# A change to a kernel

A Trainium2 kernel in raw Bass. Each change is traced through the code before it is run; then its result is given, and at the end why.

## The inputs

From the reference program:

~~~python
kernel_name = 'mk_seq_preln_d1_jaxref_r8_60f580'
_drawn_inputs = setup_inputs
def setup_inputs(seed: int=0):
    np.random.seed(seed)
    _w = jnp.asarray
    def _L0_attn_setup():
        import jax, jax.numpy as jnp
        import numpy as np
        DIM = 128
        H = 16
        HD = DIM // H
        BS = 64
        SPARSITY = 0.95
        SCALE = HD ** (-0.5)
        key = jax.random.key(seed)
        k1, k2, k3 = jax.random.split(key, 3)
        B, N = (2, 256)
        x = jax.random.normal(k1, (B, N, DIM), jnp.float32)
        qkv_w = jax.random.normal(k2, (3 * DIM, DIM), jnp.float32) * DIM ** (-0.5)
        proj_w = jax.random.normal(k3, (DIM, DIM), jnp.float32) * DIM ** (-0.5)
        proj_b = jnp.zeros((DIM,), jnp.float32)
        return {'x': x, 'qkv_w': qkv_w, 'proj_w': proj_w, 'proj_b': proj_b}
    _L0_attn_in = _L0_attn_setup()
    def _L0_ffn_setup():
        import jax, jax.numpy as jnp
        import numpy as np
        B, S, D, H, E, K = (4, 256, 128, 512, 4, 2)
        key = jax.random.key(seed)
        ks = jax.random.split(key, 7)
        s1 = 1.0 / np.sqrt(D)
        s2 = 1.0 / np.sqrt(H)
        return {'x': jax.random.normal(ks[0], (B, S, D), jnp.float32), 'w1': jax.random.uniform(ks[1], (E, D, H), jnp.float32, -s1, s1), 'b1': jax.random.uniform(ks[2], (E, H), jnp.float32, -s1, s1), 'w2': jax.random.uniform(ks[3], (E, H, D), jnp.float32, -s2, s2), 'b2': jax.random.uniform(ks[4], (E, D), jnp.float32, -s2, s2), 'wr': jax.random.uniform(ks[5], (D, E), jnp.float32, -s1, s1), 'br': jax.random.uniform(ks[6], (E,), jnp.float32, -s1, s1)}
    _L0_ffn_in = _L0_ffn_setup()
    _d = {'L0_attn_x': _L0_attn_in['x'], 'L0_attn_qkv_w': _L0_attn_in['qkv_w'], 'L0_attn_proj_w': _L0_attn_in['proj_w'], 'L0_attn_proj_b': _L0_attn_in['proj_b'], 'L0_ffn_w1': _L0_ffn_in['w1'], 'L0_ffn_b1': _L0_ffn_in['b1'], 'L0_ffn_w2': _L0_ffn_in['w2'], 'L0_ffn_b2': _L0_ffn_in['b2'], 'L0_ffn_wr': _L0_ffn_in['wr'], 'L0_ffn_br': _L0_ffn_in['br']}
    _x0 = _d['L0_attn_x']
    _d['L0_attn_x'] = jax.random.normal(jax.random.fold_in(jax.random.key(seed), 1), (16, 512, 128), dtype=_x0.dtype)
    del _x0
    return _d
def setup_inputs(seed=0):
    import zlib
    import numpy as np
    out = dict(_drawn_inputs(seed))
    spreads = {'L0_attn_proj_b': (0.0, 0.1)}
    factors = {}
    for name, (base, spread) in spreads.items():
        noise = np.random.default_rng([zlib.crc32(name.encode()), seed]).standard_normal(out[name].shape)
        drawn = base * np.exp(spread * noise) if base else spread * noise
        out[name] = jnp.asarray(drawn.astype(out[name].dtype))
    for name, factor in factors.items():
        out[name] = (out[name] * factor).astype(out[name].dtype)
    return out
~~~

## The kernel

This version passes the check below. Parts that the changes do not touch are left out, as marked.

~~~python
from contextlib import ExitStack
import numpy as np
import concourse.bass as bass
from concourse import mybir
F32 = mybir.dt.float32
F32R = mybir.dt.float32r
BF16 = mybir.dt.bfloat16
U32 = mybir.dt.uint32
U16 = mybir.dt.uint16
ALU = mybir.AluOpType
ACT = mybir.ActivationFunctionType
AXX = mybir.AxisListType.X
# ... lines 13 to 16 left out
BS = 64
M = N // BS
# ... lines 19 to 27 left out
KEYS = 2 * BS
PLANES = 3
KP = HQ * HD * PLANES
LOW, HIGH, VALUE = range(3)
# ... lines 32 to 39 left out
        self.full, self.free, self.at = full, free, {}
    def next(self, *use):
        self.at[use] = len(self.at) + 1
# ... lines 43 to 49 left out
def layer(nc, x, wqkv_t, wproj_t, proj_b, w1, b1_t, w2, b2, wr, br, ident, head_sum,
          head_one, block_rank, row_mine, row_base, expert_before, expert_rows, own_block, head_mask,
          query_rows, key_rows, out):
    with ExitStack() as ctx:
# ... lines 54 to 57 left out
        def sem(name):
            return ctx.enter_context(nc.semaphore(name))
# ... lines 60 to 90 left out
        qhi, qlo = qpair[:, 0, :], qpair[:, 1, :]
        qdiag = [sb(f"qdiag{i}", [KP, QUADS, HQ, N // 2], F32R) for i in range(2)]
        stage = sb("stage", [P, M, 3, BS], F32R)
        keys = [sb(f"keys{i}", [KP, M, QUADS, KEYS], F32R) for i in range(2)]
        vals = [sb(f"vals{i}", [P, M, KEYS]) for i in range(2)]
        qsum = sb("qsum", [P, M])
        ksum = sb("ksum", [P, M])
# ... lines 98 to 105 left out
        index = [sb(f"index{i}", [P, 1], U32) for i in range(2)]
# ... lines 107 to 118 left out
        mv2 = sb("mv2", [P, T, 2])
        veps2 = sb("veps2", [P, T])
        rstd2 = sb("rstd2", [P, T])
# ... lines 122 to 126 left out
        level, before = sb("level", [P, T, E, E]), sb("before", [P, T, E, E])
# ... lines 128 to 151 left out
        qtab = [nc.dram_tensor(f"q_table{i}", [P * PLANES, N], F32, kind="Internal").ap() for i in range(2)]
        constant = nc.dram_tensor("constant", [E, D], F32, kind="Internal").ap()
        s_ps = [ps(f"s_ps{i}", [P, 2 * N]) for i in range(2)]
        o_ps = ps("o_ps", [P, HQ, P])
# ... lines 156 to 166 stand in the diff
        bank_a, bank_v, bank_y = (Bank(sem(f"{n}_full"), sem(f"{n}_free")) for n in "avy")
        banks = {"a": (bank_a, a_ps), "v": (bank_v, v_ps), "y": (bank_y, y_ps)}
        dve_set, bias_hidden, bias_mask, experts_added, w1_copied, w1_split = (
            sem(n) for n in ("dve_set", "bias_hidden", "bias_mask", "experts_added", "w1_copied", "w1_split"))
        constant_out = sem("constant_out")
        mean_done, rstd_done, xpb_done, xn_done, xnhi_done = (
            sem(n) for n in ("mean_done", "rstd_done", "xpb_done", "xn_done", "xnhi_done"))
        veps_done, qk_done, index_done = (sem(n) for n in ("veps_done", "qk_done", "index_done"))
        q_zeroed = [sem(f"q_zeroed{g}") for g in range(2)]
        q_placed = [sem(f"q_placed{g}") for g in range(2)]
        scored, blockmaxed, shifted, exped, weighted_done = (
            sem(n) for n in ("scored", "blockmaxed", "shifted", "exped", "weighted_done"))
        o_copied, o_turned, att_done, k_high = sem("o_copied"), sem("o_turned"), sem("att_done"), sem("k_high")
        mean2_done, rstd2_done, xn2_done, split_hi, split_lo = (
            sem(n) for n in ("mean2_done", "rstd2_done", "xn2_done", "split_hi", "split_lo"))
        logits_less, gexp_done, up_full, gelued = (
            sem(n) for n in ("logits_less", "gexp_done", "up_full", "gelued"))
        gate_done, gates_out, summed = sem("gate_done"), sem("gates_out"), sem("summed")
        gate_in = [sem(f"gate_in{i}") for i in range(NG)]
        dve_step, tie_most, tie_turned = sem("dve_step"), sem("tie_most"), sem("tie_turned")
# ... lines 187 to 193 left out
        def times(b, ring):
            return b // ring + 1
        first = [(idn, ident), (wqkv, wqkv_t), (projb, proj_b)]
        second = [(hsum, head_sum), (rank, block_rank), (mine_of, row_mine), (rbase, row_base), (wproj, wproj_t),
                  (hone[0:HH].bitcast(U16), head_one), (hone[P // 2:P // 2 + HH].bitcast(U16), head_one)]
        heavy = [(w1_landing, w1.rearrange("e d h -> d e h")), (w2s, w2.rearrange("e (c p) d -> p (e c) d", p=P))]
        third = [(b1s, b1_t), (b2s, b2),
                 (earlier, expert_before), (erows, expert_rows),
# ... lines 202 to 208 stand in the diff
            return dram[:, :].rearrange("(n q) (d t s) -> t (q d) n s", q=HQ, d=HD, s=BS)[plane]
        def channels_of(dram):
            return dram[:, :].rearrange("(n h) (d c) -> (h d) n c", n=M, d=HD)
        def values_of(dram):
            return dram[:, :].rearrange("(n h) (d t s) -> t (h d) n s", n=M, d=HD, s=BS)[VALUE]
        def heads_of(ap):
            return ap.rearrange("p (h o) -> p h o", o=1)
        def block_ap(ap):
            return ap.rearrange("p (m s) -> p m s", s=BS)
        def bank_of(*use):
            return next(of for of, _ in banks.values() if use in of.at)
        def home_of(*use):
            return next(place for place in banks.values() if use in place[0].at)
        def pair_at(u):
            return divmod(u // 2, T)
        def tensor(pe):
# ... lines 225 to 238 left out
            def project(b, part, bank="a"):
                of, dst = banks[bank]
                was, part_of = of.next(part, b), slice("qkv".index(part) * D, ("qkv".index(part) + 1) * D)
                if bank != "a":
                    pe.wait_ge(bank_a.free, bank_a.at["xnT", b])
                if was:
                    pe.wait_ge(of.free, was)
                exact(dst[:], wqkvhi[:, part_of], wqkvlo[:, part_of], xnhi[:], xnlo[:]).then_inc(of.full, 1)
# ... lines 247 to 252 left out
            def scores(b, m):
# ... lines 254 to 256 left out
                if m == 0:
                    pe.wait_ge(own_k_in[j], STACKED * times(b, 2))
                if m % HALF == 0:
                    pe.wait_ge(sel_k_in[j][m // HALF], STACKED * times(b, 2))
# ... lines 261 to 264 left out
                for g in range(QUADS):
                    queries = qdiag[m // HALF][:, g, :, m % HALF * BS:(m % HALF + 1) * BS]
                    ins = pe.matmul(s_ps[i][:, g * HQ * BS:(g + 1) * HQ * BS].rearrange("p (h s) -> p h s", s=BS), keys[j][:, m, g, :],
# ... lines 268 to 270 left out
            def values(b, m):
                of, dst = banks["y" if b < 2 else "v"]
                was = of.next("values", b, m)
# ... lines 274 to 280 stand in the diff
                was = bank_v.next("max", b, m)
                pe.wait_ge(blockmaxed, 2 * (b * M + m) + 2)
                pe.wait_ge(bank_v.free, was)
                for k in range(2):
                    ins = pe.transpose(v_ps[:, k * P // 2:(k + 1) * P // 2].bitcast(BF16), rmax[m % 2][:, k, :], idn16[:])
                ins.then_inc(bank_v.full, 1)
            def shift(b, m):
                i = m % 2
                pe.wait_ge(bank_v.free, bank_v.at["max", b, m])
                for h in range(HH):
                    for half in range(2):
                        r = slice(half * P // 2, (half + 1) * P // 2)
                        ins = pe.matmul(s_ps[i][:, half * N + h * BS:half * N + (h + 1) * BS], hone[r, h, :], nmax[i][r, :],
                                        start=False, stop=True, skip_group_check=True)
                ins.then_inc(shifted, 1)
            def weighted(b, m):
# ... lines 297 to 299 left out
                pe.wait_ge(of.free, of.at["values", b, m])
# ... lines 301 to 372 left out
            def c_gates(b):
# ... lines 374 to 376 left out
                pe.transpose(a_ps[0:E * T, 0:P], gate[:].rearrange("p e t -> p (e t)"), idn[:]).then_inc(bank_a.full, 1)
            def c_turn(b, bank="y"):
# ... lines 379 to 381 left out
                pe.wait_ge(summed, (E - 1) * (b + 1))
                for k in range(T):
                    ins = pe.transpose(dst[:, k * P:(k + 1) * P], yT[:, k * P:(k + 1) * P], idn[:])
# ... lines 385 to 391 stand in the diff
                    ins = pe.matmul(y_ps[0:E, 0:D], g1m[:, k // C, k % C, :], w2s[:, k, :], start=(k == 0), stop=(k == UPS - 1))
                ins.then_inc(bank_y.full, 1)
            def bias_sum():
                was = bank_y.next("bias_sum", 0)
                pe.wait_ge(bank_y.free, was)
                pe.wait_ge(dve_set, ONES4)
                pe.matmul(y_ps[0:E, 0:D], ones4[:], cexp, start=True, stop=True).then_inc(bank_y.full, 1)
            def bias_columns():
                pe.wait_ge(bank_y.free, bank_y.next("bias_columns", 0))
                pe.wait_ge(experts_added, 1)
                pe.transpose(y_ps[:, 0:E], mexp, idn[0:E, 0:E]).then_inc(bank_y.full, 1)
            def keep_busy(times):
                pe.wait_ge(sel_out[0], 16)
                pe.wait_ge(bank_y.free, len(bank_y.at))
                for _ in range(times):
                    pe.matmul(y_ps[:, 0:3 * D], wqkvhi[:, 0:D], wqkvhi[:], start=True, stop=True)
            def begin(b):
                scores(b, 0)
                if b >= 1:
                    values(b, 0)
            def early(b):
                for m in range(M):
# ... lines 414 to 417 left out
                    if m + 1 < M and u >= 1:
                        values(b, m + 1)
                    shift(b, m)
                    if u == 0:
                        values(b, m)
                        values(b, m + 1)
                    if u >= 4 and u % 2 == 0:
                        o_columns(*pair_at(u - 4), "y")
                    if u >= 5 and u % 2:
                        o_project(*pair_at(u - 5), "y")
                    if u >= 3 and u % 2:
# ... lines 429 to 437 stand in the diff
                    if b == 1 and m == 6:
                        c_route(0, range(T))
                weighted(b, M - 1)
            pe.wait_ge(weights_in, FIRST)
            a_columns(0)
            pe.wait_ge(dve_set, WQKV_LO)
            project(0, "k", "y")
            project(0, "v", "v")
            project(0, "q")
            pe.wait_ge(attention_in, SECOND)
            a_products(0)
            a_columns(1)
            project(1, "k", "y")
            project(1, "v", "v")
            project(1, "q")
            a_products(1)
            a_columns(2)
# ... lines 455 to 460 stand in the diff
            for k in range(UPS):
                c_up(0, k)
                if k == 0:
# ... lines 464 to 559 left out
            pe.transpose(a_ps[0:1, 0:P], tiemax[:], idn[:]).then_inc(tie_turned, 1)
        def vector(v):
            steps = 0
            def step(ins):
                nonlocal steps
                steps += 1
                ins.then_inc(dve_step, 1)
                return steps
            def mean(src, stat, into, done):
                for k in range(T):
                    ins = v.bn_stats(stat[:, k, :], src[:, k, :])
                v.wait_ge(dve_step, step(ins))
# ... lines 572 to 574 left out
            def rows(src, m_v, rs, dst, done):
                for k in range(T):
                    ins = v.tensor_scalar(dst[:, k, :], src[:, k, :], m_v[:, k, 0:1], rs[:, k:k + 1], ALU.subtract, ALU.mult)
                ins.then_inc(done, 1)
            def a_stats(b):
                v.wait_ge(x_in[b % NX], 16 * times(b, NX))
# ... lines 581 to 586 left out
            def a_columns(b):
                v.wait_ge(xnhi_done, b + 1)
                v.tensor_tensor(xnlo[:], a_ps[:], xnhi[:].bitcast(F32), ALU.subtract).then_inc(bank_a.free, 1)
            def a_q_sum(b):
                v.wait_ge(bank_a.full, bank_a.at["q", b])
                return step(v.tensor_reduce(qsum[:], block_ap(a_ps[:]), AXX, ALU.add))
            def a_q_parts(b):
                if b >= 1:
# ... lines 595 to 600 stand in the diff
                total = step(v.tensor_reduce(ksum[:], kview, AXX, ALU.add))
                v.tensor_tensor(stage[:, :, 0, :], kview, stage[:, :, 1, :].bitcast(F32), ALU.subtract).then_inc(bank_a.free, 1)
                return total
            def a_k(b, bank="a"):
                of, src = banks[bank]
                kview = block_ap(src[:])
# ... lines 607 to 609 left out
                v.tensor_copy(stage[:, :, 1, :], kview).then_inc(k_high, 1)
                total = step(v.tensor_reduce(ksum[:], kview, AXX, ALU.add))
                v.wait_ge(k_high, b + 1)
                v.tensor_tensor(stage[:, :, 0, :], kview, stage[:, :, 1, :].bitcast(F32), ALU.subtract).then_inc(of.free, 1)
                return total
            def a_qk(total):
                v.wait_ge(dve_step, total)
                v.tensor_tensor(qk[:], heads_of(qsum[:]).broadcast_to([P, M, M]),
                                ksum[:].rearrange("p (o n) -> p o n", o=1).broadcast_to([P, M, M]),
                                ALU.mult).then_inc(qk_done, 1)
            def a_select(b):
# ... lines 621 to 625 left out
                v.wait_ge(dve_step, step(v.tensor_reduce(cown[:], crow[:].rearrange("p m n -> p n m"), AXX, ALU.add)))
                v.wait_ge(dve_step, step(v.tensor_reduce(ctop[:], cown[:], AXX, ALU.max)))
                v.wait_ge(dve_step, step(v.tensor_tensor(cties[:], cown[:], ctop[:].broadcast_to([P, M]), ALU.is_ge)))
                tied = step(v.tensor_reduce(ties[:, b:b + 1], cties[:], AXX, ALU.add))
                v.wait_ge(dve_step, step(v.tensor_tensor(crank[:], cties[:], rank[:], ALU.mult)))
                v.wait_ge(dve_step, step(v.tensor_reduce(cbest[:], crank[:], AXX, ALU.max)))
                if b >= 2:
                    v.wait_ge(gathered, 16 * (b - 1))
                v.tensor_scalar(index[j][:], cbest[:], -float(H), rbase[:], ALU.mult, ALU.add).then_inc(index_done, 1)
                return tied
            def block_max(b, m):
                u = b * M + m
                for half in range(2):
                    v.wait_ge(scored, 2 * u + 1 + half)
                    if half == 0 and u >= 2:
                        v.wait_ge(bank_v.full, bank_v.at["max", (u - 2) // M, (u - 2) % M])
# ... lines 642 to 644 left out
            def row_max(b, m):
                u = b * M + m
                v.wait_ge(bank_v.full, bank_v.at["max", b, m])
                if u >= 2:
                    v.wait_ge(shifted, u - 1)
                v.tensor_reduce(nmax[m % 2][:].rearrange("h (b c) -> h b c", b=2),
                                v_ps[:, 0:P].bitcast(BF16).rearrange("h (b g c) -> h b c g", b=2, g=4), AXX, ALU.max,
                                negate=True).then_inc(bank_v.free, 1)
            def o_rows(b, pair):
                n, src = b * T + pair, o_ps[:].rearrange("p a c -> p (a c)")
                if n < EARLY:
                    of, src = home_of("rows", b, pair)
# ... lines 657 to 660 left out
                v.wait_ge(dve_step, step(v.reciprocal(heads_of(rden[:]), heads[:, :, HD:HD + 1])))
                if n >= 1:
                    was = ("att", (n - 1) // T, (n - 1) % T)
                    v.wait_ge(bank_of(*was).full, bank_of(*was).at[was])
                v.tensor_tensor(att[:], heads[:, :, 0:HD], heads_of(rden[:]).broadcast_to([P, H, HD]),
                                ALU.mult).then_inc(of.free if n < EARLY else att_done, 1)
            def o_project(b, pair):
                of, src = home_of("proj", b, pair)
                v.wait_ge(of.full, of.at["proj", b, pair])
                if pair == 0:
                    v.wait_ge(xpb_done, b + 1)
                    if b >= N2:
                        v.wait_ge(out_done[b % N2], 16 * times(b - N2, N2))
# ... lines 674 to 679 left out
            def c_rows(b):
                v.wait_ge(rstd2_done, b + 1)
# ... lines 682 to 693 left out
            def c_logits(b):
# ... lines 695 to 701 left out
                v.tensor_tensor(gexp[:], logit[:], lmax[:].rearrange("p (t o) -> p t o", o=1).broadcast_to([P, T, E]),
                                ALU.subtract).then_inc(logits_less, 1)
# ... lines 704 to 706 left out
                v.wait_ge(dve_step, step(v.tensor_tensor(before[:], before[:], level[:], ALU.max)))
                return step(v.tensor_reduce(beats[:], before[:], AXX, ALU.add))
            def c_gates(b, ranked):
                v.wait_ge(dve_step, ranked)
                v.wait_ge(gexp_done, b + 1)
                v.wait_ge(dve_step, step(v.scalar_tensor_tensor(gexp[:], beats[:], 2.0, gexp[:], ALU.is_lt, ALU.mult)))
                v.wait_ge(dve_step, step(v.tensor_reduce(gsum[:], gexp[:], AXX, ALU.add)))
                v.wait_ge(dve_step, step(v.reciprocal(gsum[:], gsum[:])))
# ... lines 715 to 718 left out
            def c_gates_turned(b):
# ... lines 720 to 722 left out
                v.tensor_copy(gateT[:], a_ps[0:E * T, 0:P]).then_inc(bank_a.free, 1)
            def c_gated(b, e):
                of, i = bank_of("down", b, e), (E * b + e) % NG
                src = next(s for bank, s in banks.values() if bank is of)
                v.wait_ge(of.full, of.at["down", b, e])
                v.wait_ge(gate_in[i], 16 * times(E * b + e, NG))
                if b == 0 and e == 0:
                    v.wait_ge(bank_y.free, bank_y.at["bias_columns", 0])
                if b >= 1 and e == 0:
                    last = bank_of("turned", b - 1)
                    v.wait_ge(last.full, last.at["turned", b - 1])
                dst = yT if e == 0 else gate_cols[i]
                v.scalar_tensor_tensor(dst[:], src[:], mT[:, e:e + 1], gate_cols[i][:], ALU.add, ALU.mult).then_inc(of.free, 1)
            def c_add(b):
                of, i = bank_of("turned", b), b % N2
                src = next(s for bank, s in banks.values() if bank is of)
                v.wait_ge(of.full, of.at["turned", b])
                rows = x2[i][:].rearrange("p t d -> p (t d)")
                v.tensor_tensor(rows, src[:], rows, ALU.add).then_inc(of.free, 1)
            def bias_masked():
                v.wait_ge(bias_hidden, 1)
                v.wait_ge(experts_in, THIRD)
                v.tensor_tensor(g1m[:], erows[:], g1[:].rearrange("p e (c o) -> p e c o", o=1).broadcast_to([P, E, C, E]),
                                ALU.mult).then_inc(bias_mask, 1)
            def bias_out():
                v.wait_ge(bank_y.full, bank_y.at["bias_out", 0])
                v.tensor_tensor(cexp, y_ps[0:E, 0:D], b2s, ALU.add).then_inc(bank_y.free, 1)
            def bias_sum():
                v.wait_ge(bank_y.full, bank_y.at["bias_sum", 0])
                v.tensor_tensor(mexp, y_ps[0:E, 0:D], cexp, ALU.subtract).then_inc(bank_y.free, 1)
                v.wait_ge(bank_y.free, bank_y.at["bias_sum", 0])
# ... lines 754 to 765 left out
            v.wait_ge(weights_in, FIRST)
            v.tensor_copy(wqkvhi[:], wqkv[:]).then_inc(dve_set, 1)
            v.wait_ge(dve_set, WQKV_HI)
            v.tensor_tensor(wqkvlo[:], wqkv[:], wqkvhi[:].bitcast(F32), ALU.subtract).then_inc(dve_set, 1)
# ... lines 770 to 775 left out
            a_q_parts(0)
            v.wait_ge(attention_in, SECOND)
# ... lines 778 to 783 left out
            total = max(total, a_q_sum(1))
            a_qk(total)
            a_q_parts(1)
# ... lines 787 to 789 left out
            bias_masked()
            block_max(0, 0)
            for b in range(2):
# ... lines 793 to 811 stand in the diff
                    if b == 1 and m == 4:
                        c_rows(0)
                    if b == 1 and m == 6:
# ... lines 815 to 830 left out
            for b in range(2, B):
                ahead = b + 1 < B
                for m in range(M):
# ... lines 834 to 846 left out
                    if ahead and m == 2:
                        q_total = a_q_sum(b + 1)
                        a_q_parts(b + 1)
                    if ahead and m == 3:
                        k_total = a_k_low(b + 1)
# ... lines 852 to 888 left out
            v.tensor_reduce(tiemax[:], ties[:], AXX, ALU.max).then_inc(tie_most, 1)
            v.wait_ge(tie_turned, 1)
            v.wait_ge(dve_step, step(v.tensor_reduce(tieall[:], a_ps[0:1, 0:P], AXX, ALU.max)))
            v.tensor_scalar(tieflag[:], tieall[:], 1.5, None, ALU.is_gt)
        def scalar(act):
            def a_columns(b):
# ... lines 895 to 897 left out
                act.copy(xnhi[:], a_ps[:]).then_inc(xnhi_done, 1)
            def a_v(b, bank="a"):
                of, src = banks[bank]
# ... lines 901 to 908 stand in the diff
                act.copy(stage[:, :, 1, :], block_ap(a_ps[:])).then_inc(k_high, 1)
            def values(b, m):
                u = b * M + m
                of, src = home_of("values", b, m)
                act.wait_ge(of.full, of.at["values", b, m])
                if u >= 3:
                    act.wait_ge(weighted_done, u - 2)
                act.copy(vaug[u % 3][:, :, 0:HD], src[:, 0:P].rearrange("p (h d) -> p h d", d=HD)).then_inc(of.free, 1)
# ... lines 917 to 923 left out
            def o_copy(b, pair):
                n = b * T + pair
                act.wait_ge(weighted_done, 2 * n + 2)
                if 1 <= n <= EARLY:
                    was = ("rows", (n - 1) // T, (n - 1) % T)
                    act.wait_ge(bank_of(*was).full, bank_of(*was).at[was])
                elif n >= 1:
                    act.wait_ge(o_turned, n - EARLY)
                act.copy(oT[:].rearrange("p a c -> p (a c)"), o_ps[:].rearrange("p a c -> p (a c)")).then_inc(o_copied, 1)
            def o_columns(b, pair):
                n = b * T + pair
                of, src = home_of("att", b, pair)
                act.wait_ge(of.full, of.at["att", b, pair])
                if n >= 1:
                    was = ("proj", (n - 1) // T, (n - 1) % T)
                    act.wait_ge(bank_of(*was).full, bank_of(*was).at[was])
                act.copy(attT[:], src[:, 0:P]).then_inc(of.free, 1)
            def c_columns(b):
# ... lines 942 to 946 left out
                act.copy(xn2T[:], a_ps[:]).then_inc(bank_a.free, 1)
# ... lines 948 to 965 left out
            act.wait_ge(experts_in, THIRD)
# ... lines 967 to 969 left out
            for b in range(2):
                for m in range(M):
                    u = b * M + m
                    if m + 1 < M and u >= 1:
                        values(b, m + 1)
                    shift_exp(b, m)
                    if u == 0:
                        values(b, m)
                        values(b, m + 1)
                    if m in (2, 4, 6):
# ... lines 980 to 988 stand in the diff
                o_copy(b, T - 1)
                if b == 0:
                    values(1, 0)
            o_columns(1, T - 2)
            c_logits(0)
            for k in range(UPS):
# ... lines 995 to 997 left out
                if k == 8:
                    act.wait_ge(bank_y.full, bank_y.at["bias_columns", 0])
                    act.copy(mT[:], y_ps[:, 0:E]).then_inc(bank_y.free, 1)
                if k == UP_SPREAD:
                    values(2, 0)
# ... lines 1003 to 1032 left out
        def pool(g):
            inverses = 0
            def inverse(b, m_v, ve, rs, mean_of, done):
                nonlocal inverses
                inverses += 1
                g.wait_ge(mean_of, b + 1)
                g.tensor_scalar(ve[:], m_v[:, :, 1], EPS, None, ALU.add).then_inc(veps_done, 1)
                g.wait_ge(veps_done, inverses)
                g.tensor_tensor(rs[:], ve[:], neg_half[:], ALU.pow).then_inc(done, 1)
# ... lines 1042 to 1046 left out
            def a_select(b):
# ... lines 1048 to 1053 left out
                g.indirect_dma_start(
                    out=selected[:], out_offset=None, in_=table[b][:, :],
                    in_offset=bass.IndirectOffsetOnAxis(ap=index[j][:, 0:1], axis=0)).then_inc(gathered, 16)
            def c_split(b):
                g.wait_ge(split_hi, b + 1)
# ... lines 1059 to 1065 stand in the diff
            def c_sum(b, e):
                of = bank_of("down", b, e)
                g.wait_ge(of.free, of.at["down", b, e])
                if e >= 2:
# ... lines 1070 to 1076 left out
            inverse(0, mv, veps, rstd, mean_done, rstd_done)
            inverse(1, mv, veps, rstd, mean_done, rstd_done)
            zero_q(1)
            g.wait_ge(weights_in, FIRST)
            a_rows(0)
            a_select(0)
            a_rows(1)
            inverse(2, mv, veps, rstd, mean_done, rstd_done)
# ... lines 1085 to 1092 stand in the diff
            split_w1(3)
            inverse(3, mv, veps, rstd, mean_done, rstd_done)
            inverse(1, mv2, veps2, rstd2, mean2_done, rstd2_done)
            for b in range(2, B):
                for m in range(M):
                    if b + 1 < B:
                        if m == 1:
                            a_rows(b + 1)
                        if m == stages[3] + 1:
# ... lines 1102 to 1107 left out
                if b + 2 < B:
                    inverse(b + 2, mv, veps, rstd, mean_done, rstd_done)
                inverse(b, mv2, veps2, rstd2, mean2_done, rstd2_done)
# ... lines 1111 to 1116 left out
        def sync(s):
            def load_x(b):
                i = b % NX
                if b >= NX:
                    of = bank_of("proj", b - NX, T - 1)
                    s.wait_ge(of.free, of.at["proj", b - NX, T - 1])
                s.dma_start(xs[i][:], x[b].rearrange("(t p) d -> p t d", p=P)).then_inc(x_in[i], 16)
# ... lines 1124 to 1137 stand in the diff
                    s.wait_ge(scored, 2 * M * (b - 1))
                for t in range(PLANES):
                    s.dma_start(keys[b % 2][t::PLANES, :, :, 0:BS].bitcast(F32).rearrange("p m g k -> p (m g) k"),
                                key_rows_of(table[b], STACK[t])).then_inc(own_k_in[b % 2], 16)
            def put_q(b):
# ... lines 1143 to 1147 left out
                s.dma_start(into[:, 0, :], qhi.bitcast(F32)).then_inc(q_out, 16)
                s.dma_start(into[:, 1:3, :], qpair[:].bitcast(F32)).then_inc(q_out, 16)
            def place_q(b, half):
                s.wait_ge(q_out, 2 * 16 * (b + 1))
# ... lines 1152 to 1172 left out
            def take_values(b):
                for half in range(2):
                    s.wait_ge(sel_out[half], 16 * (b + 1))
                if b >= 2:
                    of = bank_of("values", b - 2, M - 1)
                    s.wait_ge(of.full, of.at["values", b - 2, M - 1])
                s.dma_start(vals[b % 2][:, :, BS:], values_of(chosen[b])).then_inc(sel_v_in[b % 2], 16)
# ... lines 1180 to 1190 left out
            def take_gate(b, e):
                n = E * b + e
                s.wait_ge(gates_out, 16 * (b + 1))
                if n >= NG:
                    b_was, e_was = divmod(n - NG, E)
                    if e_was == 0:
                        of = bank_of("down", b_was, e_was)
# ... lines 1198 to 1202 left out
            load_x(0)
            load(first, weights_in)
            load_x(1)
# ... lines 1206 to 1212 stand in the diff
            load(third, experts_in)
# ... lines 1214 to 1220 stand in the diff
            take_own(1)
            put_selected(1)
# ... lines 1223 to 1234 stand in the diff
            s.wait_ge(experts_added, 1)
            s.dma_start(constant, mexp).then_inc(constant_out, 16)
            for b in range(1, B):
                if b >= 2 and b + 2 < B:
                    load_x(b + 2)
                if b >= 3:
                    store(b - 3)
# ... lines 1242 to 1248 stand in the diff
                    place_q(b + 1, 1)
                if b >= 1:
                    put_gates(b - 1)
# ... lines 1252 to 1260 left out
            for b in range(B - N2, B):
                s.wait_ge(out_done[b % N2], 16 * times(b, N2))
# ... lines 1263 to 1269 left out
        turn, g_x, g_out = sem("turn"), sem("g_x"), sem("g_out")
# ... lines 1271 to 1297 left out
        def general_tensor(pe):
# ... lines 1299 to 1306 left out
            for n, name in enumerate("qk"):
                part = slice(n * D, (n + 1) * D)
                pe.wait_ge(turn, begins[name,])
                exact(a_ps[:], wqkvhi[:, part], wqkvlo[:, part], xnhi[:], xnlo[:]).then_inc(turn, 1)
# ... lines 1311 to 1316 left out
            pe.matmul(a_ps[:, 0:M * M], hsum[:], qk[:].rearrange("p m n -> p (m n)"), start=True, stop=True).then_inc(turn, 1)
            pe.wait_ge(turn, begins["bias columns",])
            pe.transpose(a_ps[0:M * M, 0:P], ceq[:].rearrange("p m n -> p (m n)"), idn[:]).then_inc(turn, 1)
            for h in range(H):
                for k in range(T):
# ... lines 1322 to 1329 left out
                    pe.wait_ge(turn, begins["values", h, k])
# ... lines 1331 to 1334 left out
            for k in range(T):
                pe.wait_ge(turn, begins["att", k])
                pe.transpose(v_ps[:, 0:P], gatt[:, k, :], idn[:]).then_inc(turn, 1)
                pe.wait_ge(turn, begins["project", k])
# ... lines 1339 to 1359 left out
        def general_vector(v):
# ... lines 1361 to 1378 left out
            v.tensor_tensor(xnlo[:], a_ps[:], xnhi[:].bitcast(F32), ALU.subtract).then_inc(turn, 1)
            for name, total in (("q sum", qsum), ("k sum", ksum)):
                v.wait_ge(turn, begins[name,])
                v.tensor_reduce(total[:], block_ap(a_ps[:]), AXX, ALU.add).then_inc(turn, 1)
            v.wait_ge(turn, begins["qk",])
            v.tensor_tensor(qk[:], heads_of(qsum[:]).broadcast_to([P, M, M]),
                            ksum[:].rearrange("p (o n) -> p o n", o=1).broadcast_to([P, M, M]), ALU.mult).then_inc(turn, 1)
# ... lines 1386 to 1389 left out
            v.tensor_reduce(cmax[:], crow[:], AXX, ALU.max).then_inc(turn, 1)
# ... lines 1391 to 1397 left out
            v.tensor_copy(gbias, a_ps[0:M * M, 0:P]).then_inc(turn, 1)
            for h in range(H):
# ... lines 1400 to 1403 left out
                for k in range(T):
                    v.wait_ge(turn, begins["max", h, k])
                    v.tensor_reduce(gmax[:], s_ps[0][:, 0:N], AXX, ALU.max, negate=True).then_inc(turn, 1)
                    v.wait_ge(turn, begins["scale", h, k])
                    v.tensor_scalar(gmax[:], gmax[:], SCALE, None, ALU.mult).then_inc(turn, 1)
                    v.wait_ge(turn, begins["inverse", h, k])
# ... lines 1410 to 1423 left out
            v.tensor_reduce(lmax[:], logit[:], AXX, ALU.max).then_inc(turn, 1)
# ... lines 1425 to 1431 left out
            v.tensor_tensor(gexp[:], logit[:], lmax[:].rearrange("p (t o) -> p t o", o=1).broadcast_to([P, T, E]),
                            ALU.subtract).then_inc(turn, 1)
# ... lines 1434 to 1438 left out
            v.tensor_reduce(beats[:], before[:], AXX, ALU.add).then_inc(turn, 1)
# ... lines 1440 to 1442 left out
            v.tensor_reduce(gsum[:], gexp[:], AXX, ALU.add).then_inc(turn, 1)
# ... lines 1444 to 1448 left out
            for e in range(E):
                v.wait_ge(turn, begins["constant", e])
                for k in range(T):
                    ins = v.scalar_tensor_tensor(x2[0][:, k, :], gm[:, e * D:(e + 1) * D], gate[:, e, k:k + 1], x2[0][:, k, :],
                                                 ALU.mult, ALU.add)
                ins.then_inc(turn, 1)
            for e in range(E):
                v.wait_ge(turn, begins["add", e])
                for k in range(T):
                    ins = v.scalar_tensor_tensor(x2[0][:, k, :], y_ps[:, k * P:(k + 1) * P], gate[:, e, k:k + 1], x2[0][:, k, :],
# ... lines 1459 to 1485 left out
        def general_pool(g):
            def inverse(names, m_v, ve, rs):
                g.wait_ge(turn, begins[names[0],])
                g.tensor_scalar(ve[:], m_v[:, :, 1], EPS, None, ALU.add).then_inc(turn, 1)
                g.wait_ge(turn, begins[names[1],])
                g.tensor_tensor(rs[:], ve[:], neg_half[:], ALU.pow).then_inc(turn, 1)
# ... lines 1492 to 1561 left out
~~~

## The check

Each version is built for the chip and then run in the instruction-level simulator with its race detector on. The run must end, and the outputs must be finite and agree with the reference within bounds. A version can fail by a data race, a semaphore race, a deadlock, NaN or inf, wrong values, a read of memory that it has not written, or a refusal by the build. The simulator fills memory that was never written with NaN and refuses most reads of bytes that still belong to an earlier tile.

## Change 1, to the kernel above

~~~diff
--- before.py
+++ after.py
@@ -156,11 +156,13 @@
         v_ps = ps("v_ps", [P, N])
         a_ps = ps("a_ps", [P, N])
         y_ps = ps("y_ps", [P, N])
-        weights_in, attention_in, experts_in, heavy_in = (
-            sem(n) for n in ("weights_in", "attention_in", "experts_in", "heavy_in"))
+        weights_in, attention_in, experts_in, heavy_in, w2_in = (
+            sem(n) for n in ("weights_in", "attention_in", "experts_in", "heavy_in", "w2_in"))
         x_in = [sem(f"x_in{i}") for i in range(NX)]
         table_out, q_out = sem("table_out"), sem("q_out")
-        own_k_in, own_v_in, sel_v_in = ([sem(f"{n}{i}") for i in range(2)] for n in ("own_k_in", "own_v_in", "sel_v_in"))
+        q_high, q_summed = sem("q_high"), sem("q_summed")
+        own_k_in, sel_v_in = ([sem(f"{n}{i}") for i in range(2)] for n in ("own_k_in", "sel_v_in"))
+        v_staged = sem("v_staged")
         sel_k_in = [[sem(f"sel_k_in{i}{half}") for half in range(2)] for i in range(2)]
         gathered, sel_out = sem("gathered"), [sem(f"sel_out{half}") for half in range(2)]
         out_done = [sem(f"out_done{i}") for i in range(N2)]
@@ -202,7 +204,7 @@
                  (wrs, wr), (brs, br), (own, own_block),
                  (hmask, head_mask)]
         PLACED = HQ * 16
-        FIRST, SECOND, THIRD, HEAVY = 16 * len(first), 16 * len(second), 16 * len(third), 16 * len(heavy)
+        FIRST, SECOND, THIRD = 16 * len(first), 16 * len(second), 16 * len(third)
         STACKED = 16 * PLANES
         stages = (2, 3, 4, 5)
         def key_rows_of(dram, plane):
@@ -274,7 +276,8 @@
                 if was:
                     pe.wait_ge(of.free, was)
                 if m == 0:
-                    pe.wait_ge(own_v_in[b % 2], 16 * times(b, 2))
+                    own_of = bank_of("v", b)
+                    pe.wait_ge(own_of.free, own_of.at["v", b])
                     pe.wait_ge(sel_v_in[b % 2], 16 * times(b, 2))
                 pe.transpose(dst[:, 0:P], vals[b % 2][:, m, :], idn[:]).then_inc(of.full, 1)
             def row_max(b, m):
@@ -385,7 +388,7 @@
                 ins.then_inc(of.full, 1)
             def bias_out():
                 was = bank_y.next("bias_out", 0)
-                pe.wait_ge(heavy_in, HEAVY)
+                pe.wait_ge(w2_in, 16)
                 pe.wait_ge(bank_y.free, was)
                 pe.wait_ge(bias_mask, 1)
                 for k in range(UPS):
@@ -429,9 +432,9 @@
                         o_rows(*pair_at(u - 3), "v")
                     if m >= 1:
                         weighted(b, m - 1)
-                    if b == 0 and m in stages[:3]:
-                        project(2, "qkv"[stages.index(m)])
-                    if b == 0 and m == stages[3]:
+                    if b == 0 and m in (2, 4):
+                        project(2, "k" if m == 2 else "v")
+                    if b == 0 and m == 6:
                         a_products(2)
                     if b == 1 and m == 5:
                         c_columns(0)
@@ -455,6 +458,7 @@
             keep_busy(10)
             begin(0)
             pe.wait_ge(dve_set, IDN16)
+            project(2, "q")
             early(0)
             begin(1)
             early(1)
@@ -595,6 +599,17 @@
                     v.wait_ge(q_out, 2 * 16 * b)
                 v.wait_ge(dve_step, step(v.tensor_copy(qhi, a_ps[:])))
                 v.tensor_tensor(qlo, a_ps[:], qhi.bitcast(F32), ALU.subtract).then_inc(bank_a.free, 1)
+            def a_q_early(b):
+                v.wait_ge(bank_a.full, bank_a.at["q", b])
+                v.tensor_reduce(qsum[:], block_ap(a_ps[:]), AXX, ALU.add).then_inc(q_summed, 1)
+            def a_q_low(b):
+                v.wait_ge(q_high, 1)
+                v.tensor_tensor(qlo, a_ps[:], qhi.bitcast(F32), ALU.subtract).then_inc(bank_a.free, 1)
+            def a_k_sum(b):
+                v.wait_ge(k_high, b + 1)
+                return step(v.tensor_reduce(ksum[:], block_ap(a_ps[:]), AXX, ALU.add))
+            def a_k_rest(b):
+                v.tensor_tensor(stage[:, :, 0, :], block_ap(a_ps[:]), stage[:, :, 1, :].bitcast(F32), ALU.subtract).then_inc(bank_a.free, 1)
             def a_k_low(b):
                 kview = block_ap(a_ps[:])
                 v.wait_ge(k_high, b + 1)
@@ -793,19 +808,23 @@
                 for m in range(M):
                     u = b * M + m
                     row_max(b, m)
+                    if u == 0:
+                        a_q_early(2)
+                    if u == 2:
+                        a_q_low(2)
+                    if u == 3:
+                        k_total = a_k_sum(2)
+                    if u == 4:
+                        a_k_rest(2)
+                        v.wait_ge(q_summed, 1)
+                        a_qk(k_total)
                     if m + 1 < M:
                         block_max(b, m + 1)
                     if u >= 5 and u % 2:
                         o_project(*pair_at(u - 5))
                     if u >= 3 and u % 2:
                         o_rows(*pair_at(u - 3))
-                    if b == 0 and m == 2:
-                        q_total = a_q_sum(2)
-                        a_q_parts(2)
-                    if b == 0 and m == 3:
-                        k_total = a_k_low(2)
-                        a_qk(max(q_total, k_total))
-                    if b == 0 and m == 5:
+                    if b == 0 and m == 6:
                         tied = a_select(2)
                     if b == 1 and m == 3:
                         c_stats(0)
@@ -901,8 +920,16 @@
                 act.wait_ge(of.full, of.at["v", b])
                 if b >= 1:
                     act.wait_ge(table_out, 16 * b)
-                    act.wait_ge(own_v_in[(b - 1) % 2], 16 * times(b - 1, 2))
-                act.copy(stage[:, :, 2, :].bitcast(F32), block_ap(src[:])).then_inc(of.free, 1)
+                act.copy(stage[:, :, VALUE, :].bitcast(F32), block_ap(src[:])).then_inc(v_staged, 1)
+                if b >= 2:
+                    last = bank_of("values", b - 2, M - 1)
+                    act.wait_ge(last.full, last.at["values", b - 2, M - 1])
+                act.copy(vals[b % 2][:, :, 0:BS], block_ap(src[:])).then_inc(of.free, 1)
+            def a_q_high(b):
+                act.wait_ge(bank_a.full, bank_a.at["q", b])
+                act.wait_ge(q_summed, 1)
+                act.wait_ge(q_out, 2 * 16 * b)
+                act.copy(qhi, a_ps[:]).then_inc(q_high, 1)
             def a_k_high(b):
                 act.wait_ge(bank_a.full, bank_a.at["k", b])
                 act.wait_ge(table_out, 16 * b)
@@ -980,9 +1007,11 @@
                         o_copy(b, (m - 2) // 2)
                     if u >= 4 and u % 2 == 0:
                         o_columns(*pair_at(u - 4))
-                    if b == 0 and m == stages[1]:
+                    if b == 0 and m == 1:
+                        a_q_high(2)
+                    if b == 0 and m == 2:
                         a_k_high(2)
-                    if b == 0 and m == stages[2]:
+                    if b == 0 and m == 4:
                         a_v(2)
                     if b == 1 and m == 5:
                         c_columns(0)
@@ -1059,7 +1088,7 @@
                 g.tensor_tensor(xn2lo[:], xn2T[:], xn2hi[:].bitcast(F32), ALU.subtract).then_inc(split_lo, 1)
             def split_w1(e):
                 if e == 0:
-                    g.wait_ge(heavy_in, HEAVY)
+                    g.wait_ge(heavy_in, 16)
                 g.tensor_copy(w1hi[:, e, :], w1_landing[:, e, :]).then_inc(w1_copied, 1)
                 g.wait_ge(w1_copied, e + 1)
                 g.tensor_tensor(w1lo[:, e, :], w1_landing[:, e, :], w1hi[:, e, :].bitcast(F32), ALU.subtract).then_inc(w1_split, 1)
@@ -1085,8 +1114,8 @@
             a_select(1)
             a_rows(2)
             a_select(2)
+            inverse(0, mv2, veps2, rstd2, mean2_done, rstd2_done)
             split_w1(0)
-            inverse(0, mv2, veps2, rstd2, mean2_done, rstd2_done)
             split_w1(1)
             split_w1(2)
             c_split(0)
@@ -1124,14 +1153,10 @@
             def load(arrays, arrived):
                 for dst, src in arrays:
                     s.dma_start(dst if isinstance(dst, bass.AP) else dst[:], src).then_inc(arrived, 16)
-            def put_table(b, of_k, of_v):
+            def put_table(b, of_k):
                 s.wait_ge(of_k.free, of_k.at["k", b])
-                s.wait_ge(of_v.free, of_v.at["v", b])
+                s.wait_ge(v_staged, b + 1)
                 s.dma_start(channels_of(table[b]), stage[:].bitcast(F32).rearrange("p n t s -> p n (t s)")).then_inc(table_out, 16)
-                if b >= 2:
-                    of = bank_of("values", b - 2, M - 1)
-                    s.wait_ge(of.full, of.at["values", b - 2, M - 1])
-                s.dma_start(vals[b % 2][:, :, 0:BS], stage[:, :, VALUE, :].bitcast(F32)).then_inc(own_v_in[b % 2], 16)
             def take_own(b):
                 s.wait_ge(table_out, 16 * (b + 1))
                 if b >= 2:
@@ -1206,7 +1231,7 @@
             s.wait_ge(dve_set, HONE_ZERO)
             load(second, attention_in)
             load_x(2)
-            put_table(0, bank_y, bank_v)
+            put_table(0, bank_y)
             put_q(0)
             take_own(0)
             place_q(0, 0)
@@ -1214,7 +1239,7 @@
             put_selected(0)
             take_keys(0, 0)
             take_values(0)
-            put_table(1, bank_y, bank_v)
+            put_table(1, bank_y)
             take_keys(0, 1)
             place_q(0, 1)
             put_q(1)
@@ -1223,12 +1248,13 @@
             take_selected(1)
             put_q(2)
             place_q(1, 0)
-            put_table(2, bank_a, bank_a)
+            put_table(2, bank_a)
             place_q(1, 1)
-            load(heavy, heavy_in)
+            load(heavy[:1], heavy_in)
             take_own(2)
             put_selected(2)
             take_selected(2)
+            load(heavy[1:], w2_in)
             place_q(2, 0)
             load_x(3)
             place_q(2, 1)
@@ -1242,7 +1268,7 @@
                 if b >= 2 and b + 1 < B:
                     put_q(b + 1)
                     place_q(b + 1, 0)
-                    put_table(b + 1, bank_a, bank_a)
+                    put_table(b + 1, bank_a)
                     take_own(b + 1)
                     put_selected(b + 1)
                     take_selected(b + 1)
~~~

### Trace

1. The hunks in order.
 - Semaphores: `w2_in`, `q_high`, `q_summed` and `v_staged` are new; `own_v_in` is gone.
 - `HEAVY` is gone.
 - PE `values`, m == 0: waits for `bank_v`/`bank_a` free of `("v", b)` instead of `own_v_in`.
 - PE `bias_out`: waits `w2_in` 16.
 - PE `early`: batch 2's k at m=2, v at m=4, products at m=6; its q goes before `early(0)`.
 - DVE: new `a_q_early`, `a_q_low`, `a_k_sum`, `a_k_rest`, placed at u = 0, 2, 3, 4; `a_select(2)` at m=6.
 - ACT `a_v`: copies a_ps to `stage` and then to `vals`, with a new wait between; new `a_q_high`; calls at m = 1, 2, 4.
 - Pool: `split_w1` waits 16; `inverse(0, mv2...)` moves ahead of `split_w1(0)`.
 - SP: `put_table` loses its own-value DMA; the heavy load is split in two.

2. Removed waits. Who now orders `vals[b % 2][:, :, 0:BS]`? Its writer moves from an SP DMA to ACT, which ends with `.then_inc(of.free, 1)`. PE's `values(b, 0)` waits `own_of.free` at `("v", b)`, so the read follows the write. The old WAR wait for the last transpose of batch b-2 sat in `put_table` on SP; it now sits in `a_v` on ACT. For `stage[:, :, VALUE, :]`, the readers are now only the table DMA, covered by `act.wait_ge(table_out, 16 * b)`. Memory order closes here; the moved wait needs its queue checked for progress (step 6).

3. Heavy loads. `load(heavy[:1], heavy_in)` gives 16 for w1 alone, and `split_w1` reads only `w1_landing`. `load(heavy[1:], w2_in)` gives 16 for w2s, which `bias_out` reads after `pe.wait_ge(w2_in, 16)`. Each semaphore has one DMA, so 16 means all data landed, as the Trainium skill's page "DMA: Bandwidth & Descriptors" states.

4. Batch 2's q. PE: `project(2, "q")` on bank a waits for free of the previous use, xnT 2, ahead of `early(0)`.
 - DVE u=0: after `row_max(0, 0)`, `a_q_early` waits q full, reduces a_ps into qsum, q_summed = 1.
 - ACT m=1: `a_q_high` waits q_summed 1 and q_out 64. SP reaches `put_q(1)` before `take_own(1)`, and nothing printed ahead of it needs `early(0)`; so 64 arrives. It writes qhi, q_high = 1.
 - DVE u=2: `a_q_low` waits q_high 1 and frees bank a.
 DVE and ACT therefore never read a_ps together: the two waits alternate them. Is the qlo overwrite ordered after the `put_q(1)` DMA? ACT waited q_out 64 before q_high, so yes. The ACT copy into an F32R view from PSUM has the same form as `a_k_high`'s.

5. Batch 2's k. PE m=2 issues `project(2, "k")` last, waiting for the free from DVE u=2; DVE needs only `row_max(0, 2)` on PE, which is earlier in that trip. ACT m=2: `a_k_high(2)` waits k full and table_out 32 (`put_table(1)`), k_high = 3. DVE u=3: `a_k_sum` waits k_high 3. DVE u=4: `a_k_rest` writes plane 0 and frees bank a, then `a_qk` waits q_summed and the k step. PE m=4 then issues `project(2, "v")`, after `o_columns(0, 0)`, whose att rows come from DVE u=3. All of these advance.

6. Batch 2's v on ACT. In the loop at b=0, m=4, after `o_copy(0, 1)` and `o_columns(0, 0)`, ACT runs `a_v(2)`:
 - waits v full: met by PE m=4;
 - `act.wait_ge(table_out, 16 * b)`: 32, met;
 - copies to stage, v_staged = 3;
 - b = 2, so `last = bank_of("values", b - 2, M - 1)`, which is values(0, M-1). The m tests for 6 and the shapes (512 tokens, BS 64) give M = 8, so this is values(0, 7), on bank y since `"y" if b < 2`.
 ACT then waits for the full count of values(0, 7) in the middle of trip m=4.

7. When does PE issue values(0, 7)? In `early(0)`: `if m + 1 < M and u >= 1: values(b, m + 1)`, so at m = 6. Before its transpose comes `pe.wait_ge(of.free, was)` on bank y, where the earlier uses include values(0, 6), issued by PE at m=5.

8. Who frees values(0, 6)? ACT's `values(b, m)`, ending `.then_inc(of.free, 1)`. ACT calls `values(0, 6)` from `if m + 1 < M and u >= 1: values(b, m + 1)` at its own trip m=5. That trip follows m=4 on the same queue, and the Trainium skill's "PSUM — Partial Sum Buffer" calls the ScalarE queue strict FIFO. ACT is parked inside trip m=4.

9. Could another release satisfy the wait? Bank y's free count rises once per use. With values(0, 6) unreleased, the count stops short of `was`, which counts every use before values(0, 7). The bank semaphores have no spare increment: each printed consumer adds one for its own use. Could values(0, 7) sit on another bank or be issued earlier? `of, dst = banks["y" if b < 2 else "v"]` fixes the bank, and `begin(0)` skips values for b = 0; the u == 0 branch issues only values 0 and 1. So no.

10. The cycle: ACT trip 4 waits for PE's values(0, 7) full; PE waits for bank y free of values(0, 6); that release is ACT trip 5. A second closing edge: `shift_exp(0, 5)` is also ACT trip 5, and PE's `weighted` of block 5, in trip m=6, uses its exponentials. In the earlier version this wait stood on SP in `put_table(2)`, so ACT ran on to trip 7 and the wait resolved; moving it to ACT four trips too early makes the circle.

11. Remaining places. For b=0 and b=1, `a_v` skips the new wait, so the prologue is unaffected. For b ≥ 3 the placement of `a_v` is in lines left out; no guess is made. Pool: `inverse(0, mv2...)` ahead of `split_w1(0)` now waits mean2_done before the split, which depends on batch 0's statistics at b=1, m=3 on DVE; that is not reached because of step 10, and the first w1 use on PE comes after `early(1)`.

12. Weighing. No unordered access was found: q, k, vals and stage are each ordered by a wait. The stall in steps 6 to 10 depends on no timing, because every edge is program order on one engine or a counter that cannot be filled otherwise. ACT stops at b=0, m=4 and PE at m=6 at the latest, so no output is completed. The forecast is a deadlock.

Verdict before the run: it deadlocks (chance of passing: 3 in 100).

### Result

The version deadlocked.

~~~text
DeadlockException: Deadlock detected!
simulate(): machine quiescent with 10 timeline(s) still parked — deadlock:
  Core 0: PE waits for ACT, ACT waits for PE.
  The program has branches, so an instruction said to be still to come may never run.
  Core 0: PE is stuck at I-393 (Matmult, kernel.py:339): y_free (Sem132) is 9 and must be >= 10. ACT I-12453 (TensorCopy, kernel.py:943) would add 1, but comes 2 instructions after I-12450, where ACT is stuck; 98 more instructions would add to it.
  Core 0: ACT is stuck at I-12450 (TensorCopy, kernel.py:927): y_full (Sem131) is 10 and must be >= 12. PE I-393 (Matmult, kernel.py:339) would add 1, but PE is stuck at it; 97 more instructions would add to it.
  Core 0: PL is stuck at I-14429 (EventSemaphore, just before kernel.py:1083): index_done (Sem147) is 2 and must be >= 3. DVE I-9385 (TensorScalarPtr, kernel.py:649) would add 1, but comes 18 instructions after I-9355, where DVE is stuck; 13 more instructions would add to it.
  Core 0: DVE is stuck at I-9355 (EventSemaphore, just before kernel.py:689): y_full (Sem131) is 10 and must be >= 11. PE I-393 (Matmult, kernel.py:339) would add 1, but PE is stuck at it; 97 more instructions would add to it.
  Core 0: SP is stuck at I-14940 (DMACopy, kernel.py:1183): scored (Sem152) is 14 and must be >= 16. PE I-425 (Matmult, kernel.py:269) would add 1, but comes 27 instructions after I-393, where PE is stuck; 241 more instructions would add to it.
~~~

## Trying a fix

Steps 6 to 10 found this circle. ACT's y_full wait for 12 is `values(0, 7)`; it withholds `values(0, 6)`, the y_free of 10 that PE needs. PE stops one use earlier than step 10 put it: DVE's y_full 11 is `o_project(0, 0)` in trip m=5.

~~~diff
--- before.py
+++ after.py
@@ -922,4 +922,8 @@
                     act.wait_ge(table_out, 16 * b)
                 act.copy(stage[:, :, VALUE, :].bitcast(F32), block_ap(src[:])).then_inc(v_staged, 1)
+                if b != 2:
+                    a_v_own(b, bank)
+            def a_v_own(b, bank="a"):
+                of, src = banks[bank]
                 if b >= 2:
                     last = bank_of("values", b - 2, M - 1)
@@ -1014,4 +1018,6 @@
                     if b == 0 and m == 4:
                         a_v(2)
+                    if b == 0 and m == 6:
+                        a_v_own(2)
                     if b == 1 and m == 5:
                         c_columns(0)
~~~

At ACT's trip 6, `values(0, 7)` has already met the full wait, so the copy into vals can run. Bank a stays held from trip 4, but its next use is `a_products(2)`, last in PE's trip 6, after everything ACT needs there. DVE's `a_select(2)` follows it. The table DMA still starts on v_staged from trip 4. The order and bank counts stay as they were. What remains is a later fault in left-out lines, or in the moved Pool and heavy-load work, that the first stop hid. Chance of passing: 82 in 100.

The patched version passed the check.

The run confirms that the moved copy ends the circle and that the later work which the forecast feared passes the check; the patched version was not run on a chip. The patch cures the fault. Bank a now stays held from ACT's trip 4 to its trip 6, but its next printed use is `a_products(2)`. The call of `a_v` for b ≥ 3 is in left-out lines, and its wait stays unchanged.

## Why change 1 failed

The rule comes from the code, with strict FIFO for ScalarE from the Trainium skill's "PSUM — Partial Sum Buffer": an in-order engine must not wait for what needs its own later instruction. In the kernel before change 1 SP held this wait, in `put_table(2)`, so ACT ran on. A chip would hang too, as the waits are real; not run.

The trace in hindsight. The forecast was right. Steps 6 to 8 decided it: the wait for values(0, 7) at ACT trip 4, and the release of values(0, 6) at trip 5.

Step 10 says "four trips too early": PE issues values(0, 7) at m = 6 and ACT waits at m = 4, so two trips.

Steps 7 to 9 follow PE's wait at values(0, 7), which could not be met either, and leave out the use before it. PE stops there, at `o_project(0, 0)` in m = 5; both need the same missing release.

Step 1 names a_ps as what `a_v` copies. That holds for batch 2; batches 0 and 1 project v into bank v, so there the source is v_ps.

The second edge in step 10, through `weighted`, does not close a cycle: in PE's trip m = 6, `values(b, m + 1)` stands before `weighted(b, m - 1)`, so values(0, 7) does not wait behind the `weighted` of block 5.

Step 11 leaves b ≥ 3 open, and the failing run does not reach it; in the patched version `a_v` still comes to that wait for b ≥ 3, through `a_v_own`, and the version passes.

To carry over. When a wait moves to another in-order queue, or to an earlier place on its own, list what the awaited event needs, the releases of earlier bank uses included, and check that none of it comes from a later instruction of the queue that now waits.
